# A change to a kernel

A Trainium2 kernel in raw Bass. Each change is traced through the code before it is run; then its result is given, and at the end why.

## The inputs

From the reference program:

~~~python
kernel_name = 'mk_hybrid_d1_jaxref_r8_ac2b22'
~~~

The reference program's inputs, by name, type and shape:

~~~text
L0_attn_a_x: float32 [4, 512, 128]
L0_attn_a_norm_weight: float32 [128]
L0_attn_a_w_qkv: float32 [384, 128]
L0_attn_a_temperature: float32 [8, 1, 1]
L0_attn_a_w_out: float32 [128, 128]
L0_attn_b_W_qkv: float32 [128, 384]
L0_attn_b_b_qkv: float32 [384]
L0_attn_b_W_proj: float32 [128, 128]
L0_attn_b_b_proj: float32 [128]
L0_ffn_router_w: float32 [8, 128]
L0_ffn_actor_w1: float32 [50, 128]
L0_ffn_actor_b1: float32 [50]
L0_ffn_actor_w2: float32 [6, 50]
L0_ffn_actor_b2: float32 [6]
L0_ffn_gate_w: float32 [8, 336, 128]
L0_ffn_up_w: float32 [8, 336, 128]
L0_ffn_down_w: float32 [8, 128, 336]
~~~

## The kernel

This version passes the check below. Parts that the changes do not touch are left out, as marked.

~~~python
from contextlib import ExitStack
import concourse.bass as bass
from concourse import mybir
F32 = mybir.dt.float32
F32R = mybir.dt.float32r
BF16 = mybir.dt.bfloat16
ALU = mybir.AluOpType
ACT = mybir.ActivationFunctionType
AX_X = mybir.AxisListType.X
P = 128
NB = 4
T = 512
NT = T // P
D = 128
H, DH = 8, 16
E, I, CH = 8, 336, 21
KMAX, AH = 6, 50
LN_EPS, RMS_EPS = 1e-5, 1e-6
B_SCALE = 8 ** -0.5 / 10
X10, X25, X85, X95 = (-2.1972245773362196, -1.0986122886681098, 1.7346010553881064, 2.9444389791664403)
LAG = 3
WCH = 3
WCOLS = WCH * P
NSTAGE = 6
NEG = -1e30
C_QKV, C_OUT, C_BQKV, C_BPROJ, C_ROUTER, C_ACTOR = 0, 384, 512, 896, 1024, 1032
C_ALL = C_ACTOR + P
A_STEPS = [(0, "stats"), (1, "xn"), (3, "xT"), (5, "aqk", 0), (6, "aqk", 1), (8, "av"), (9, "asim"), (10, "ass"),
           (11, "ascale"), (13, "asT"), (14, "amax"), (15, "aexp"), (16, "anorm"), (18, "aT"), (20, "aav"), (22, "y")]
B_STEPS = ([(0, "stats"), (1, "xn"), (3, "xT"), (4, "xl"), (6, "bqk", 0), (7, "bqk", 1), (7, "bqkl", 0), (8, "bqkl", 1)]
           + [(10 + 4 * i, "bs", i) for i in range(NT)]
           + [(11 + 4 * i + part, "bsp", i, part) for i in range(NT) for part in range(4)]
           + [(15, "bv"), (17, "bvl"), (27, "bexp")]
           + [(29 + j, "bpl", j) for j in range(NT)] + [(28 + j, "bpT", j) for j in range(NT)]
           + [(32, "bo", 0), (34, "bo", 1), (35, "bol"), (36, "by"), (37, "byx")])
B_EVERY = 22
A_STARTS = (-42, -30, 0, 18)
F_STEPS = [(0, "stats"), (1, "xn"), (3, "xT"), (4, "xl"), (6, "route"), (7, "rexp"), (7, "inner", 0), (8, "inner", 1),
           (9, "rsum"), (10, "rrank"), (10, "tanh"), (11, "gelu"), (13, "act"), (14, "actk"), (16, "sbc")]
SHIFTS = 2
F_AHEAD = 21
TURNS = dict(xT=1, aqk=1, av=1, asim=1, asT=1, aT=1, aav=1, y=1, route=2, act=1, sbc=1, yT=1,
             bqk=1, bv=1, bs=1, bpT=1, bo=1, by=1)
FREED_BY = dict(asim="ascale", asT="amax", act="actk", bpT="bpl", bo="bol", by="byx")
COST = dict(stats=(0, 0, 1.2), xn=(0, 0, 1.1), xT=(.4, .5, 0), xl=(0, 0, .6), aqk=(.9, 1, 0), av=(.9, .5, 0),
            asim=(1.3, 0, 0), ass=(0, 0, .1), ascale=(0, 0, .3), asT=(.1, 0, 0), amax=(0, 0, .5), aexp=(0, 3, 0),
            anorm=(0, 0, .3), aT=(.1, .2, 0), aav=(.9, .5, 0), y=(.9, 0, .6), route=(2, 1.1, .3), rexp=(0, 2.7, 0),
            rsum=(0, 0, 1.3), rrank=(0, 0, 1.1), tanh=(0, .5, 0), gelu=(0, 0, .6), act=(.9, 0, 0), actk=(0, 0, 1.9),
            sbc=(.4, .5, 0), yT=(.4, 0, .6), bqk=(.7, 1, 0), bqkl=(0, 0, .6), bs=(.7, .5, 0), bsp=(0, 0, .9),
            bv=(.7, 0, .6), bvl=(0, 0, 1), bexp=(0, 4.6, 0), bpT=(.4, .5, 0), bpl=(0, 0, .6), bo=(1.3, .3, 0),
            bol=(0, 0, .6), by=(.7, 0, 0), byx=(0, 0, 1.4))
DEBT = 1.0
def thread(kind, b, steps, start):
    norm = ("stats", "xn", "xT", "xl")
    return [start, [(s[0], (s[1], kind, b) if s[1] in norm else (s[1], b) + s[2:])
                    for s in sorted(steps, key=lambda v: v[0])], 0]
def needs(s):
    kind, b = s[0], s[-1] if s[0] in ("stats", "xn", "xT", "xl") else s[1]
    prev = b - 1
    if kind == "stats":
        return {"A": [], "F": [("y", b) if b < NB else ("byx", b - NB)], "B": [("yT", b)]}[s[1]]
    if kind == "xT" and s[1] == "A":
        return [("av", prev)]
    if kind in ("xT", "xl") and s[1] == "B":
        return [("bv", prev)]
    return {"aqk": [("asim", prev)], "av": [("aav", prev)], "aexp": [("aT", prev)], "ascale": [("asT", prev), ("amax", prev)],
            "ass": [("ascale", prev)], "aT": [("aav", prev)], "aav": [("y", prev)], "amax": [("aexp", prev)],
            "bqk": [("bs", prev, NT - 1)], "bs": [("bpT", prev, NT - 1)], "bvl": [("bo", prev, 1)],
            "bv": [("bvl", prev)], "bpT": [("bo", prev, 1)], "bexp": [("byx", prev)], "bo": [("by", prev)],
            "route": [("act", prev)], "rsum": [("actk", prev)], "actk": [("sbc", prev)]}.get(kind, [])
def plan():
    last = CH * 2 * NB
    threads = [thread("F", n, F_STEPS, CH * n - F_AHEAD) for n in range(2 * NB)]
    threads += [[CH * (n + 1) + 3, [(0, ("yT", n))], 0] for n in range(2 * NB - 1)]
    threads += [thread("B", b, B_STEPS, CH + 3 + B_EVERY * b) for b in range(NB)]
    threads += [thread("A", b, A_STEPS, A_STARTS[b]) for b in range(NB)]
    pieces = [("wp", j) for j in range(3 * CH // WCH)]
    steps, done, order = [], set(), {}
    free_after = []
    debt = [0.0, 0.0]
    def ready(s):
# ... lines 82 to 92 left out
        return all(len(free_after) + i < 3 or free_after[len(free_after) + i - 3] in done for i in range(n))
    def add(s):
        steps.append(s)
        done.add(s)
        if s[0] == "stats":
            order[s[1:]] = len(order)
        if s[0] in TURNS and not (s[0] == "bo" and s[2]):
            by = s
            if s[0] == "xT" and s[1] != "A":
                by = ("xl",) + s[1:]
            if s[0] in FREED_BY:
                by = (FREED_BY[s[0]],) + (s[1:2] if s[0] == "bo" else s[1:])
            free_after.extend([by] * TURNS[s[0]])
    for k in range(A_STARTS[0], last):
        if k >= 0:
            if k % CH == 0:
                assert ("sbc", k // CH) in done, k
            add(("gu", k))
            if k >= LAG:
                add(("down", k - LAG))
            if k:
                add(("hl", k - 1))
        if pieces and (k >= 0 or k >= A_STARTS[0] + 5 and len(pieces) > 3 * CH // WCH - NSTAGE):
            add(pieces.pop(0))
        pe = 1.9
        act, dve = debt[0] + 1.0, debt[1] + 1.2
        for th in threads:
            while th[1] and th[0] + th[1][0][0] <= k:
                s = th[1][0][1]
                cost = COST.get(s[0], (0, 0, 0))
                late = k >= 0 and th[2] < SHIFTS and (act + cost[1] > pe + cost[0] + DEBT + (cost[1] > 2) * 3 or dve + cost[2] > pe + cost[0] + DEBT)
                if not ready(s) or late:
                    th[0] += 1
                    th[2] += 1
                    break
                th[1].pop(0)
                add(s)
                pe, act, dve = pe + cost[0], act + cost[1], dve + cost[2]
        debt = [max(0.0, act - pe), max(0.0, dve - pe)]
    assert not any(th[1] for th in threads)
    for s in [("hl", last - 1), *[("down", k) for k in range(last - LAG, last)], ("yT", 2 * NB - 1)]:
        add(s)
    return steps, order
def build(nc, x_d, small_d, gate_d, up_d, down_d, w2_d, cols_d, rows_d, out_d):
    steps, norm_no = plan()
    turn_of = {}
    turns = 0
# ... lines 140 to 148 left out
    with ExitStack() as ctx:
        base = (nc.sbuf_base + 63) // 64 * 64
        cursor = [base]
        def sb(name, shape, dt=F32):
            size = 1
            for n in shape[1:]:
                size *= n
            size = (size * (2 if dt == BF16 else 4) + 31) // 32 * 32
            t = nc.alloc_sbuf_tensor_at(name, shape, dt, offset=cursor[0])
            cursor[0] += size
            return t
        X = sb("X", [P, NB * NT, D])
# ... lines 161 to 163 left out
        raw = sb("raw", [P, C_ALL])
        SWh, SWl = (sb(n, [P, C_ALL - C_BQKV], F32R) for n in ("SWh", "SWl"))
        ident = sb("ident", [P, P])
        w2 = sb("w2", [AH, KMAX + 2])
        cols = sb("cols", [P, 6])
# ... lines 169 to 194 left out
        YT = sb("YT", [P, T])
        sbc = [sb(f"sbc{i}", [P, T]) for i in range(2)]
# ... lines 197 to 204 left out
        oA = sb("oA", [P, T])
        ss, rs = (sb(n, [P, 2]) for n in ("ss", "rs"))
        simT, sim, attn, attnT = (sb(n, [P, P]) for n in ("simT", "sim", "attn", "attnT"))
        qn, amx, ars, ari = (sb(n, [P, 1]) for n in ("qn", "amx", "ars", "ari"))
# ... lines 209 to 216 left out
        Sb = sb("Sb", [P, NT, T])
# ... lines 218 to 220 left out
        bmx = sb("bmx", [P, NT])
        brs = sb("brs", [P, NT])
# ... lines 223 to 226 left out
        bank = [ctx.enter_context(nc.psum_tensor(f"bank{i}", [P, 512], F32)) for i in range(8)]
        OACC = bank[7]
        def sem(name):
            return ctx.enter_context(nc.semaphore(name))
        x_loaded = [sem(f"x_loaded{b}") for b in range(NB)]
        small_loaded = sem("small_loaded")
# ... lines 233 to 236 left out
        dve_did = sem("dve_did")
        etemp_ready = sem("etemp_ready")
        bq_ready = sem("bq_ready")
        wn_ready = sem("wn_ready")
        swh_ready, swl_ready = sem("swh_ready"), sem("swl_ready")
        wh_ready, wl_dve, wl_pool = sem("wh_ready"), sem("wl_dve"), sem("wl_pool")
        stats_ready, rstd_ready, xn_ready, xh_ready = (sem(n) for n in ("stats_ready", "rstd_ready", "xn_ready", "xh_ready"))
        m_full = [sem(f"m_full{i}") for i in range(3)]
        m_free = [sem(f"m_free{i}") for i in range(3)]
        sums_ready, norms_ready, simT_ready, simx_ready, aexp_done, attn_ready = (
            sem(n) for n in ("sums_ready", "norms_ready", "simT_ready", "simx_ready", "aexp_done", "attn_ready"))
        exp8_ready, factor_ready, inner_ready, th_ready, g_ready, sx_ready = (
            sem(n) for n in ("exp8_ready", "factor_ready", "inner_ready", "th_ready", "g_ready", "sx_ready"))
        pr_ready = sem("pr_ready")
        pe_sub = sem("pe_sub")
        g_full, silu_done, u_full, t2_done, a_done = (sem(n) for n in ("g_full", "silu_done", "u_full", "t2_done", "a_done"))
        ahi_done, alo_done, down_done, y_free = (sem(n) for n in ("ahi_done", "alo_done", "down_done", "y_free"))
        qf_ready, qh_ready, qkl_ready, v_ready = (sem(n) for n in ("qf_ready", "qh_ready", "qkl_ready", "v_ready"))
        sp_ready, bexp_done = sem("sp_ready"), sem("bexp_done")
        pth_ready, oth_ready = sem("pth_ready"), sem("oth_ready")
        mk_ready = sem("mk_ready")
        stored = sem("stored")
        def m_bank(t):
            return bank[4 + t % 3]
        def wait_full(eng, t):
            eng.wait_ge(m_full[t % 3], t // 3 + 1)
        def wait_free(eng, t):
            eng.wait_ge(m_free[t % 3], t // 3 + 1)
        def n_free(t):
            return m_free[t % 3]
        def piece_of(j):
            hi, lo = ((WGh, WGl), (WUh, WUl), (WDh, WDl))[j % 3]
            at = slice(j // 3 * WCOLS, j // 3 * WCOLS + WCOLS)
            return (w[:, :, :].rearrange("p c n -> p (c n)")[:, at] for w in (hi, lo))
        block = ctx.enter_context(nc.Block())
        @block.sync
        def _(sp):
            xv = x_d.rearrange("b (i p) c -> p b i c", p=P)
            sp.dma_start(X[:, 0:NT, :], xv[:, 0]).then_inc(x_loaded[0], 16)
            sp.dma_start(raw[:, :], small_d).then_inc(small_loaded, 16)
            sp.dma_start(cols[:, :], cols_d).then_inc(small_loaded, 16)
            sp.dma_start(X[:, NT:2 * NT, :], xv[:, 1]).then_inc(x_loaded[1], 16)
            sp.dma_start(rows[:, :], rows_d.partition_broadcast(P)).then_inc(rows_loaded, 16)
            sp.dma_start(w2[:, 0:KMAX], w2_d).then_inc(small_loaded, 16)
            for s in steps:
                if s[0] == "wp":
                    j = s[1]
                    if j >= NSTAGE:
                        i = j - NSTAGE
                        sp.wait_ge(wl_pool if i % 3 == 2 else wl_dve, i // 3 + 1 if i % 3 == 2 else i // 3 * 2 + i % 3 + 1)
                    at = j // 3 * WCOLS
                    sp.dma_start(stage[j % NSTAGE][:, :], (gate_d, up_d, down_d)[j % 3][:, at:at + WCOLS])\
# ... lines 289 to 292 left out
            for b in range(NB):
                wait_free(sp, turn_of["yT", NB + b])
                sp.dma_start(out_d.rearrange("b (i p) c -> p b i c", p=P)[:, b], X[:, NT * b:NT * b + NT, :])\
                  .then_inc(stored, 16)
            sp.wait_ge(stored, 16 * NB)
        @block.gpsimd
        def _(pool):
            did = [0]
            def chain(ins):
                did[0] += 1
                ins.then_inc(pool_did, 1)
                pool.wait_ge(pool_did, did[0])
            def head_mask():
                for e in range(H):
                    own = hmask[:, e * DH:e * DH + DH]
                    chain(pool.memset(own, 0.0))
                    chain(pool.affine_select(out=own, in_=own, compare_op=ALU.is_ge, fill=NEG, base=-e * DH,
                                             pattern=[[0, DH]], channel_multiplier=1))
                    r = pool.affine_select(out=own, in_=own, compare_op=ALU.is_ge, fill=NEG, base=e * DH + DH - 1,
                                           pattern=[[0, DH]], channel_multiplier=-1)
                r.then_inc(consts_ready, 1)
# ... lines 314 to 318 left out
            for s in steps:
                kind = s[0]
                if kind == "stats":
                    _, what, b = s
                    seq = norm_no[what, b]
                    if seq == 0:
                        pool.wait_ge(consts_ready, 1)
                    pool.wait_ge(stats_ready, seq + 1)
                    mv, rt, rstd = mvs[seq % 2], rts[seq % 2], rstds[seq % 2]
                    if seq >= 2:
                        pool.wait_ge(xn_ready, seq - 1)
                    by, more = (1.0 + RMS_EPS, RMS_EPS * LN_EPS) if what == "A" else (1.0, LN_EPS)
                    chain(pool.tensor_scalar(rt[:, :], mv[:, :, 1], by, more, ALU.mult, ALU.add))
# ... lines 332 to 334 left out
                if kind == "ass":
                    b = s[1]
                    pool.wait_ge(sums_ready, b + 1)
                    if b:
                        wait_free(pool, turn_of["asT", b - 1])
                    pool.tensor_tensor(rs[:, :], ss[:, :], nhalf[:, 0:2], ALU.pow).then_inc(norms_ready, 1)
                if kind == "wp" and s[1] % 3 == 2:
                    j = s[1]
                    pool.wait_ge(wh_ready, j + 1)
                    hi, lo = piece_of(j)
                    pool.tensor_tensor(lo, stage[j % NSTAGE][:, :], hi.bitcast(F32), ALU.subtract).then_inc(wl_pool, 1)
                if kind == "inner" and s[2] == 0:
                    wait_free(pool, turn_of["route", s[1]] + 1)
                    pool.tensor_scalar(hq[:, :], hq[:, :], 0.044715, 1.0, ALU.mult, ALU.add).then_inc(factor_ready, 1)
                if kind == "inner" and s[2] == 1:
                    pool.wait_ge(factor_ready, s[1] + 1)
                    pool.tensor_tensor(hq[:, :], hq[:, :], xa[:, :], ALU.mult).then_inc(inner_ready, 1)
                if kind == "gu":
                    k = s[1]
                    pool.wait_ge(t2_done, k + 1)
                    pool.wait_ge(silu_done, k + 1)
                    pool.tensor_tensor(t2[k % 3][:, :], t2[k % 3][:, :], sl[k % 2][:, :], ALU.mult).then_inc(a_done, 1)
        @block.scalar
        def _(act):
            act.wait_ge(small_loaded, 48)
            act.activation(etemp[:, :], cols[:, 5:6], ACT.Exp).then_inc(etemp_ready, 1)
            act.activation(SWh[:, :], raw[:, C_BQKV:C_ALL], ACT.Copy).then_inc(swh_ready, 1)
            act.activation(bq[:, :], cols[:, 1:2], ACT.Copy, scale=B_SCALE).then_inc(bq_ready, 1)
            for s in steps:
                kind = s[0]
                if kind == "xT":
# ... lines 366 to 368 left out
                    if what == "A":
                        if b:
                            wait_full(act, turn_of["av", b - 1])
                        act.activation(xaT[:, :], m_bank(t)[:, :], ACT.Copy).then_inc(n_free(t), 1)
                        continue
                    if what == "F" and b >= 2:
                        act.wait_ge(u_full, CH * (b - 1))
                    if what == "B" and b:
                        wait_full(act, turn_of["bv", b - 1])
                    dst = xhF[b % 2] if what == "F" else xhS
                    act.activation(dst[:, :], m_bank(t)[:, :], ACT.Copy).then_inc(xh_ready, 1)
                if kind == "aqk":
                    _, b, j = s
# ... lines 382 to 386 left out
                    act.activation(sq[:, 2 * j:2 * j + 2, :, :], tiles, ACT.Square)
                    act.activation(qk[:, 2 * j:2 * j + 2, :, :], tiles, ACT.Copy).then_inc(n_free(t), 1)
                if kind == "av":
                    b = s[1]
                    t = turn_of[s]
                    wait_full(act, t)
                    if b:
                        wait_full(act, turn_of["aav", b - 1])
                    act.activation(vT[:, :], m_bank(t)[:, :], ACT.Copy).then_inc(n_free(t), 1)
                if kind == "aexp":
                    b = s[1]
                    act.wait_ge(simx_ready, b + 1)
                    if b:
                        wait_full(act, turn_of["aT", b - 1])
                    act.activation(attn[:, :], sim[:, :], ACT.Exp, bias=amx[:, 0:1], accum_out=ars[:, 0:1])\
                       .then_inc(aexp_done, 1)
                if kind == "aT":
                    b = s[1]
                    t = turn_of[s]
                    wait_full(act, t)
                    act.activation(attnT[:, :], m_bank(t)[:, 0:P], ACT.Copy).then_inc(n_free(t), 1)
                if kind == "aav":
                    b = s[1]
                    t = turn_of[s]
                    wait_full(act, t)
                    if b:
                        wait_full(act, turn_of["y", b - 1])
                    act.activation(oA[:, :], m_bank(t)[:, :], ACT.Copy).then_inc(n_free(t), 1)
                if kind == "wp":
                    j = s[1]
                    act.wait_ge(stage_loaded[j % NSTAGE], 16 * (j // NSTAGE + 1))
                    hi, _lo = piece_of(j)
                    act.activation(hi, stage[j % NSTAGE][:, :], ACT.Copy).then_inc(wh_ready, 1)
                if kind == "rexp":
                    act.wait_ge(pe_sub, s[1] + 1)
                    act.activation(pe_[:, :, :], pe_[:, :, :], ACT.Exp).then_inc(exp8_ready, 1)
                if kind == "route":
                    n = s[1]
# ... lines 425 to 429 left out
                    act.activation(hq[:, :], m_bank(t + 1)[0:AH, :], ACT.Square, bias=cols[0:AH, 4:5])\
                       .then_inc(n_free(t + 1), 1)
                if kind == "tanh":
                    n = s[1]
                    act.wait_ge(inner_ready, n + 1)
                    act.activation(hq[:, :], hq[:, :], ACT.Tanh, scale=0.7978845608028654).then_inc(th_ready, 1)
                if kind == "sbc":
                    n = s[1]
                    t = turn_of[s]
                    wait_full(act, t)
                    if n >= 2:
                        act.wait_ge(t2_done, CH * (n - 1))
                    act.activation(sbc[n % 2][:, :], m_bank(t)[:, :], ACT.Copy).then_inc(n_free(t), 1)
                if kind == "gu":
                    k = s[1]
# ... lines 445 to 448 left out
                if kind == "hl":
                    k = s[1]
                    act.wait_ge(a_done, k + 1)
                    if k >= 2:
                        act.wait_ge(down_done, k - 1)
                    act.activation(ah[k % 2][:, :], t2[k % 3][:, :], ACT.Copy).then_inc(ahi_done, 1)
                if kind == "down" and s[1] % CH == CH - 1:
                    n = s[1] // CH
                    act.wait_ge(down_done, CH * (n + 1))
                    if n:
                        wait_full(act, turn_of["yT", n - 1])
                    act.activation(YT[:, :], OACC[:, :], ACT.Copy).then_inc(y_free, 1)
                if kind == "bqk":
                    _, b, j = s
# ... lines 463 to 473 left out
                    else:
                        act.activation(full[:, :], m_bank(t)[:, :], ACT.Identity, bias=cols[:, 2:3]).then_inc(qf_ready, 1)
                    act.wait_ge(qf_ready, 2 * b + j + 1)
                    act.activation(hi[:, :], full[:, :], ACT.Copy).then_inc(n_free(t), 1)
                if kind == "bs":
                    _, b, i = s
                    t = turn_of[s]
                    wait_full(act, t)
                    if b:
                        wait_full(act, turn_of["bpT", b - 1, NT - 1])
                    act.activation(Sb[:, i, :], m_bank(t)[:, :], ACT.Copy).then_inc(n_free(t), 1)
                if kind == "bexp":
                    b = s[1]
                    for i in range(NT):
                        act.wait_ge(sp_ready, NT * b + i + 1)
                        act.activation(Sb[:, i, :], Sb[:, i, :], ACT.Exp, bias=bmx[:, i:i + 1],
                                       accum_out=brs[:, i:i + 1]).then_inc(bexp_done, 1)
                if kind == "bpT":
                    _, b, j = s
                    t = turn_of[s]
                    wait_full(act, t)
                    if b:
                        wait_full(act, turn_of["bo", b - 1, 0])
                    act.activation(PTh[:, j, :], m_bank(t)[:, :], ACT.Copy).then_inc(pth_ready, 1)
                if kind == "bo" and s[2] == 1:
                    b = s[1]
                    t = turn_of["bo", b, 0]
                    wait_full(act, t)
                    if b:
                        wait_full(act, turn_of["by", b - 1])
                    act.activation(oTh[:, :], m_bank(t)[:, :], ACT.Copy).then_inc(oth_ready, 1)
        @block.vector
        def _(dve):
            did = [0]
            def chain(ins):
                did[0] += 1
                ins.then_inc(dve_did, 1)
                dve.wait_ge(dve_did, did[0])
# ... lines 512 to 518 left out
            for s in steps:
                kind = s[0]
                if kind == "stats":
# ... lines 522 to 529 left out
                    mv = mvs[seq % 2]
                    if seq:
                        dve.wait_ge(stats_ready, seq)
                    for i in range(NT):
                        r = dve.bn_stats(bst[:, i, :], X[:, NT * q + i, :])
                    chain(r)
                    for i in range(NT):
                        r = dve.bn_aggr(mv[:, i, :], bst[:, i, :])
                    r.then_inc(stats_ready, 1)
                    if seq == 0:
                        dve.wait_ge(small_loaded, 48)
                        dve.tensor_scalar(raw[:, 0:384], raw[:, 0:384], cols[:, 0:1], None, ALU.mult).then_inc(wn_ready, 1)
                        dve.wait_ge(wn_ready, 1)
                        dve.wait_ge(swh_ready, 1)
                        dve.tensor_tensor(SWl[:, :], raw[:, C_BQKV:C_ALL], SWh[:, :].bitcast(F32), ALU.subtract)\
                           .then_inc(swl_ready, 1)
                if kind == "xn":
                    _, what, b = s
                    q = b % NB
                    seq = norm_no[what, b]
                    mv, rstd, xn = mvs[seq % 2], rstds[seq % 2], xns[seq % 2]
                    if seq >= 2:
                        wait_full(dve, xT_turn[seq - 2])
                    dve.wait_ge(rstd_ready, seq + 1)
                    for i in range(NT):
                        r = dve.tensor_scalar(xn[:, i, :], X[:, NT * q + i, :], mv[:, i, 0:1], rstd[:, i:i + 1],
                                              ALU.subtract, ALU.mult)
                    r.then_inc(xn_ready, 1)
                if kind == "xl":
                    _, what, b = s
                    t = turn_of["xT", what, b]
                    dst, hi = (xlF[b % 2], xhF[b % 2]) if what == "F" else (xlS, xhS)
                    dve.wait_ge(xh_ready, split_no[what, b] + 1)
                    if what == "B" and b:
                        wait_full(dve, turn_of["bv", b - 1])
                    dve.tensor_tensor(dst[:, :], m_bank(t)[:, :], hi[:, :].bitcast(F32), ALU.subtract).then_inc(n_free(t), 1)
                if kind == "wp" and s[1] % 3 != 2:
                    j = s[1]
                    dve.wait_ge(wh_ready, j + 1)
                    hi, lo = piece_of(j)
                    dve.tensor_tensor(lo, stage[j % NSTAGE][:, :], hi.bitcast(F32), ALU.subtract).then_inc(wl_dve, 1)
                if kind == "ass":
                    b = s[1]
                    t = turn_of["asim", b]
                    wait_full(dve, t)
                    if b:
                        dve.wait_ge(norms_ready, b)
                    dve.tensor_scalar(ss[:, :], m_bank(t)[:, P:P + 2], 1e-24, None, ALU.max).then_inc(sums_ready, 1)
                if kind == "ascale":
                    b = s[1]
                    t = turn_of["asim", b]
                    dve.wait_ge(norms_ready, b + 1)
                    if b == 0:
                        dve.wait_ge(etemp_ready, 1)
                    dve.tensor_tensor(qn[:, :], rs[:, 1:2], etemp[:, 0:1], ALU.mult)
                    dve.tensor_scalar(simT[:, :], m_bank(t)[:, 0:P], rs[:, 0:1], None, ALU.mult).then_inc(n_free(t), 1)
                if kind == "amax":
                    b = s[1]
                    t = turn_of["asT", b]
                    if b == 0:
                        dve.wait_ge(consts_ready, 2)
                    else:
                        dve.wait_ge(aexp_done, b)
                    wait_full(dve, t)
                    dve.scalar_tensor_tensor(sim[:, :], m_bank(t)[:, 0:P], qn[:, 0:1], hmask[:, :], ALU.mult, ALU.add)\
                       .then_inc(n_free(t), 1)
                    wait_free(dve, t)
                    dve.tensor_reduce(amx[:, 0:1], sim[:, :], AX_X, ALU.max, negate=True).then_inc(simx_ready, 1)
                if kind == "anorm":
                    b = s[1]
                    dve.wait_ge(aexp_done, b + 1)
                    chain(dve.reciprocal(ari[:, :], ars[:, :]))
                    dve.tensor_scalar(attn[:, :], attn[:, :], ari[:, 0:1], None, ALU.mult).then_inc(attn_ready, 1)
                if kind in ("y", "yT"):
                    t = turn_of[s]
                    q = s[1] % NB
                    wait_full(dve, t)
                    xs = X[:, NT * q:NT * q + NT, :].rearrange("p i d -> p (i d)")
                    dve.tensor_tensor(xs, m_bank(t)[:, :], xs, ALU.add).then_inc(n_free(t), 1)
                if kind == "route":
                    n = s[1]
                    t = turn_of[s]
# ... lines 612 to 614 left out
                    dve.tensor_tensor(pe_[:, :, :], lg, p4[:, 0].unsqueeze(2).to_broadcast([P, NT, E]),
                                      ALU.subtract).then_inc(pe_sub, 1)
                    dve.wait_ge(pe_sub, n + 1)
                    dve.tensor_copy(p4[:, 5], p4[:, 0]).then_inc(n_free(t), 1)
                if kind == "rsum":
                    n = s[1]
# ... lines 621 to 635 left out
                if kind == "gelu":
                    n = s[1]
                    dve.wait_ge(th_ready, n + 1)
                    dve.scalar_tensor_tensor(hq[:, :], hq[:, :], 1.0, xa[:, :], ALU.add, ALU.mult).then_inc(g_ready, 1)
                if kind == "actk":
                    n = s[1]
# ... lines 642 to 646 left out
                    dve.scalar_tensor_tensor(al_[:, :, :], lg, 0.5,
                                             rows[:, 256:262].unsqueeze(1).to_broadcast([P, NT, KMAX]),
                                             ALU.mult, ALU.add).then_inc(n_free(t), 1)
                    wait_free(dve, t)
                    chain(dve.tensor_scalar(al_[:, :, :], al_[:, :, :], 30.0, -30.0, ALU.min, ALU.max))
                    chain(dve.tensor_reduce(p4[:, 3], al_[:, :, :], AX_X, ALU.max))
                    chain(dve.tensor_tensor(av_[:, :, :], al_[:, :, :], p4[:, 3].unsqueeze(2).to_broadcast([P, NT, KMAX]), ALU.is_ge))
                    chain(dve.scalar_tensor_tensor(av_[:, :, :], av_[:, :, :], -16.0, kidx[:, :, :], ALU.mult, ALU.add))
                    chain(dve.tensor_reduce(p4[:, 4], av_[:, :, :], AX_X, ALU.min))
                    chain(dve.scalar_tensor_tensor(rk[:, :, :], rk[:, :, :], -16.0,
                                                   p4[:, 4].unsqueeze(2).to_broadcast([P, NT, E]), ALU.add, ALU.is_lt))
                    if n:
                        wait_full(dve, turn_of["sbc", n - 1])
                    dve.tensor_tensor(sx[:, :, :, :], rk[:, :, :].unsqueeze(3).to_broadcast([P, NT, E, P // E]),
                                      pr[:, :, :].unsqueeze(3).to_broadcast([P, NT, E, P // E]), ALU.mult).then_inc(sx_ready, 1)
                if kind == "gu":
                    k = s[1]
                    if k % CH == 0:
                        wait_free(dve, turn_of["sbc", k // CH])
                    dve.wait_ge(u_full, k + 1)
                    if k >= 3:
                        dve.wait_ge(alo_done, k - 2)
                    dve.tensor_tensor(t2[k % 3][:, :], bank[2 + k % 2][:, :], sbc[k // CH % 2][:, :],
                                      ALU.mult).then_inc(t2_done, 1)
                if kind == "hl":
                    k = s[1]
# ... lines 673 to 675 left out
                    dve.tensor_tensor(alo[k % 2][:, :], t2[k % 3][:, :], ah[k % 2][:, :].bitcast(F32),
                                      ALU.subtract).then_inc(alo_done, 1)
                if kind == "bqkl":
                    _, b, j = s
                    wait_free(dve, turn_of["bqk", b, j])
                    full, hi, lo = ((qF, qh, ql), (kF, kh, kl))[j]
                    dve.tensor_tensor(lo[:, :], full[:, :], hi[:, :].bitcast(F32), ALU.subtract).then_inc(qkl_ready, 1)
                if kind == "bv":
                    b = s[1]
                    t = turn_of[s]
                    wait_full(dve, t)
                    dve.tensor_tensor(vF[:, :, :], m_bank(t)[:, :].rearrange("p (i d) -> p i d", d=D),
                                      rows[:, 0:P].unsqueeze(1).to_broadcast([P, NT, D]), ALU.add).then_inc(n_free(t), 1)
                if kind == "bvl":
                    b = s[1]
                    wait_free(dve, turn_of["bv", b])
                    if b:
                        wait_full(dve, turn_of["bo", b - 1, 0])
                    chain(dve.tensor_copy(vh[:, :, :], vF[:, :, :]))
                    dve.tensor_tensor(vl[:, :, :], vF[:, :, :], vh[:, :, :].bitcast(F32), ALU.subtract).then_inc(v_ready, 1)
                if kind == "bsp":
                    _, b, i, part = s
                    x_ = Sb[:, i, :]
                    step_no = 3 * (NT * b + i)
                    if part == 0:
                        wait_free(dve, turn_of["bs", b, i])
                        dve.tensor_scalar(mk[0][:, :], x_, X10 / 10, 2.0, ALU.is_ge, ALU.mult)
                        chain(dve.tensor_scalar(mk[1][:, :], x_, X25 / 10, 7.0, ALU.is_ge, ALU.mult))
                        dve.tensor_tensor(mk[0][:, :], mk[0][:, :], mk[1][:, :], ALU.add).then_inc(mk_ready, 1)
                    if part == 1:
                        dve.tensor_scalar(mk[2][:, :], x_, X85 / 10, 5.0, ALU.is_gt, ALU.mult)
                        chain(dve.tensor_scalar(mk[3][:, :], x_, X95 / 10, 5.0, ALU.is_gt, ALU.mult))
                        dve.tensor_tensor(mk[2][:, :], mk[2][:, :], mk[3][:, :], ALU.add).then_inc(mk_ready, 1)
                    if part == 2:
                        dve.wait_ge(mk_ready, step_no + 2)
                        chain(dve.tensor_tensor(mk[0][:, :], mk[0][:, :], mk[2][:, :], ALU.add))
                        dve.scalar_tensor_tensor(x_, mk[0][:, :], 1.0, x_, ALU.add, ALU.mult).then_inc(mk_ready, 1)
                    if part == 3:
                        dve.wait_ge(mk_ready, step_no + 3)
                        dve.tensor_reduce(bmx[:, i:i + 1], x_, AX_X, ALU.max, negate=True).then_inc(sp_ready, 1)
                if kind == "bpl":
                    _, b, j = s
                    t = turn_of["bpT", b, j]
                    dve.wait_ge(pth_ready, NT * b + j + 1)
                    if b:
                        wait_full(dve, turn_of["bo", b - 1, 0])
                    dve.tensor_tensor(PTl[:, j, :], m_bank(t)[:, :], PTh[:, j, :].bitcast(F32), ALU.subtract).then_inc(n_free(t), 1)
                    if j == 0:
                        dve.reciprocal(bri[:, :], brs[:, :])
                if kind == "bol":
                    b = s[1]
                    t = turn_of["bo", b, 0]
                    dve.wait_ge(oth_ready, b + 1)
                    dve.tensor_tensor(oTl[:, :], m_bank(t)[:, :], oTh[:, :].bitcast(F32), ALU.subtract).then_inc(n_free(t), 1)
                if kind == "byx":
                    b = s[1]
# ... lines 732 to 737 left out
                    xs = X[:, NT * b:NT * b + NT, :]
                    dve.tensor_tensor(xs, xs, bt[:, :, :], ALU.add).then_inc(n_free(t), 1)
        @block.tensor
        def _(pe):
            def turn(t):
                if t >= 3:
                    wait_free(pe, t - 3)
                return m_bank(t)
            def three(out, lh, ll, rh, rl, start=True, stop=True):
                pe.matmul(out, lh, rh, start=start, stop=False)
                pe.matmul(out, lh, rl, start=False, stop=False)
                return pe.matmul(out, ll, rh, start=False, stop=stop)
            def swide(c, n):
                return SWh[:, c - C_BQKV:c - C_BQKV + n], SWl[:, c - C_BQKV:c - C_BQKV + n]
            pe.wait_ge(consts_ready, 1)
            for s in steps:
# ... lines 754 to 763 left out
                if kind == "aqk":
                    _, b, j = s
                    t = turn_of[s]
                    if b == 0:
                        pe.wait_ge(wn_ready, 1)
                    wait_free(pe, turn_of["xT", "A", b])
                    m = turn(t)
# ... lines 771 to 791 left out
                    r.then_inc(m_full[t % 3], 1)
                if kind == "asT":
                    b = s[1]
                    t = turn_of[s]
                    wait_free(pe, turn_of["asim", b])
                    pe.transpose(turn(t)[:, 0:P], simT[:, :], ident[:, :]).then_inc(m_full[t % 3], 1)
                if kind == "aT":
                    b = s[1]
                    t = turn_of[s]
                    pe.wait_ge(attn_ready, b + 1)
                    pe.transpose(turn(t)[:, 0:P], attn[:, :], ident[:, :]).then_inc(m_full[t % 3], 1)
                if kind == "aav":
                    b = s[1]
                    t = turn_of[s]
                    wait_free(pe, turn_of["aT", b])
                    pe.matmul(turn(t)[:, :], attnT[:, :], vT[:, :], start=True, stop=True).then_inc(m_full[t % 3], 1)
                if kind == "y":
                    b = s[1]
                    t = turn_of[s]
                    wait_free(pe, turn_of["aav", b])
                    m = turn(t)
                    for i in range(NT):
# ... lines 814 to 816 left out
                if kind == "route":
                    n = s[1]
                    t = turn_of[s]
                    if n == 0:
                        pe.wait_ge(swl_ready, 1)
                    wait_free(pe, turn_of["xT", "F", n])
                    xh, xl = xhF[n % 2], xlF[n % 2]
# ... lines 824 to 931 left out
def kernel(L0_attn_a_x, L0_attn_a_norm_weight, L0_attn_a_w_qkv, L0_attn_a_temperature, L0_attn_a_w_out,
# ... lines 933 to 955 left out
    def hidden_cols(w):
        return np.ascontiguousarray(a(w).reshape(E, CH, 16, D).transpose(3, 1, 0, 2).reshape(D, CH * P))
# ... lines 958 to 968 left out
    args = [nc.dram_tensor(f"in_{n}", v.shape, F32, kind="ExternalInput").ap() for n, v in arrays.items()]
    args.append(nc.dram_tensor("out", arrays["x"].shape, F32, kind="ExternalOutput").ap())
# ... lines 971 to 974 left out
~~~

## The check

Each version is built for the chip and then run in the instruction-level simulator with its race detector on. The run must end, and the outputs must be finite and agree with the reference within bounds. A version can fail by a data race, a semaphore race, a deadlock, NaN or inf, wrong values, a read of memory that it has not written, or a refusal by the build. The simulator fills memory that was never written with NaN and refuses most reads of bytes that still belong to an earlier tile. The race detector takes semaphore waits and drains, with what follows from them, as order. Queue order serves between TensorE's matmuls and transposes, except in the row-tile case below; on another engine it does not order a compute instruction's write after an earlier compute instruction's read, whatever the distance. It also counts as data races, when nothing orders them, two engines on one PSUM bank and 32-partition quadrant, reads included; two matmuls from different row tiles of one tiling mode into one bank and quadrant; and two Pool instructions in which different Q7 cores both read or both write the same 16 partitions, the cores being counted from each operand's start partition. A wait on an engine's compute instruction covers its earlier compute instructions. Most reads of SBUF or PSUM bytes last written under another tensor's name are refused, padding included.

## Change 1, to the kernel above

~~~diff
--- before.py
+++ after.py
@@ -26,28 +26,30 @@
 C_QKV, C_OUT, C_BQKV, C_BPROJ, C_ROUTER, C_ACTOR = 0, 384, 512, 896, 1024, 1032
 C_ALL = C_ACTOR + P
 A_STEPS = [(0, "stats"), (1, "xn"), (3, "xT"), (5, "aqk", 0), (6, "aqk", 1), (8, "av"), (9, "asim"), (10, "ass"),
-           (11, "ascale"), (13, "asT"), (14, "amax"), (15, "aexp"), (16, "anorm"), (18, "aT"), (20, "aav"), (22, "y")]
+           (11, "ascale"), (13, "asT"), (14, "amax"), (15, "aexp"), (17, "aT"), (19, "aav"), (21, "y")]
+BEXP_AT = ((15, 0), (19, 1), (23, 2), (27, 3))
 B_STEPS = ([(0, "stats"), (1, "xn"), (3, "xT"), (4, "xl"), (6, "bqk", 0), (7, "bqk", 1), (7, "bqkl", 0), (8, "bqkl", 1)]
            + [(10 + 4 * i, "bs", i) for i in range(NT)]
            + [(11 + 4 * i + part, "bsp", i, part) for i in range(NT) for part in range(4)]
-           + [(15, "bv"), (17, "bvl"), (27, "bexp")]
-           + [(29 + j, "bpl", j) for j in range(NT)] + [(28 + j, "bpT", j) for j in range(NT)]
-           + [(32, "bo", 0), (34, "bo", 1), (35, "bol"), (36, "by"), (37, "byx")])
-B_EVERY = 22
+           + [(15, "bv"), (17, "bvl"), *[(at, "bexp", i) for at, i in BEXP_AT]]
+           + [(30 + j, "bpl", j) for j in range(NT)] + [(29 + j, "bpT", j) for j in range(NT)]
+           + [(32, "bo", 0), (34, "bo", 1), (35, "bol"), (37, "by"), (38, "byx")])
+B_EVERY = 21
 A_STARTS = (-42, -30, 0, 18)
 F_STEPS = [(0, "stats"), (1, "xn"), (3, "xT"), (4, "xl"), (6, "route"), (7, "rexp"), (7, "inner", 0), (8, "inner", 1),
            (9, "rsum"), (10, "rrank"), (10, "tanh"), (11, "gelu"), (13, "act"), (14, "actk"), (16, "sbc")]
-SHIFTS = 2
+GU_AFTER = {("tanh", 0): 0, ("act", 0): 1}
+SHIFTS = 1
 F_AHEAD = 21
 TURNS = dict(xT=1, aqk=1, av=1, asim=1, asT=1, aT=1, aav=1, y=1, route=2, act=1, sbc=1, yT=1,
              bqk=1, bv=1, bs=1, bpT=1, bo=1, by=1)
 FREED_BY = dict(asim="ascale", asT="amax", act="actk", bpT="bpl", bo="bol", by="byx")
 COST = dict(stats=(0, 0, 1.2), xn=(0, 0, 1.1), xT=(.4, .5, 0), xl=(0, 0, .6), aqk=(.9, 1, 0), av=(.9, .5, 0),
             asim=(1.3, 0, 0), ass=(0, 0, .1), ascale=(0, 0, .3), asT=(.1, 0, 0), amax=(0, 0, .5), aexp=(0, 3, 0),
-            anorm=(0, 0, .3), aT=(.1, .2, 0), aav=(.9, .5, 0), y=(.9, 0, .6), route=(2, 1.1, .3), rexp=(0, 2.7, 0),
+            aT=(.1, .2, .1), aav=(.9, .5, 0), y=(.9, 0, .6), route=(2, 1.1, .3), rexp=(0, 2.7, 0),
             rsum=(0, 0, 1.3), rrank=(0, 0, 1.1), tanh=(0, .5, 0), gelu=(0, 0, .6), act=(.9, 0, 0), actk=(0, 0, 1.9),
             sbc=(.4, .5, 0), yT=(.4, 0, .6), bqk=(.7, 1, 0), bqkl=(0, 0, .6), bs=(.7, .5, 0), bsp=(0, 0, .9),
-            bv=(.7, 0, .6), bvl=(0, 0, 1), bexp=(0, 4.6, 0), bpT=(.4, .5, 0), bpl=(0, 0, .6), bo=(1.3, .3, 0),
+            bv=(.7, 0, .6), bvl=(0, 0, 1), bexp=(0, 1.2, 0), bpT=(.4, .5, 0), bpl=(0, 0, .6), bo=(1.3, .3, 0),
             bol=(0, 0, .6), by=(.7, 0, 0), byx=(0, 0, 1.4))
 DEBT = 1.0
 def thread(kind, b, steps, start):
@@ -66,7 +68,7 @@
     return {"aqk": [("asim", prev)], "av": [("aav", prev)], "aexp": [("aT", prev)], "ascale": [("asT", prev), ("amax", prev)],
             "ass": [("ascale", prev)], "aT": [("aav", prev)], "aav": [("y", prev)], "amax": [("aexp", prev)],
             "bqk": [("bs", prev, NT - 1)], "bs": [("bpT", prev, NT - 1)], "bvl": [("bo", prev, 1)],
-            "bv": [("bvl", prev)], "bpT": [("bo", prev, 1)], "bexp": [("byx", prev)], "bo": [("by", prev)],
+            "bv": [("bvl", prev)], "bpT": [("bo", prev, 1)], "bexp": [("byx", prev), ("bsp", b, s[-1], 3)], "bo": [("by", prev)],
             "route": [("act", prev)], "rsum": [("actk", prev)], "actk": [("sbc", prev)]}.get(kind, [])
 def plan():
     last = CH * 2 * NB
@@ -103,11 +105,17 @@
             if s[0] in FREED_BY:
                 by = (FREED_BY[s[0]],) + (s[1:2] if s[0] == "bo" else s[1:])
             free_after.extend([by] * TURNS[s[0]])
-    for k in range(A_STARTS[0], last):
-        if k >= 0:
-            if k % CH == 0:
-                assert ("sbc", k // CH) in done, k
-            add(("gu", k))
+    k = A_STARTS[0] - 1
+    while k < last - 1:
+        if k + 1 < 0 or (k + 1) % CH or ("sbc", (k + 1) // CH) in done:
+            k += 1
+        else:
+            for th in threads:
+                th[0] -= 1
+        if k >= 0 and ("um", k) not in done:
+            if k >= 2:
+                add(("gu", k))
+            add(("um", k))
             if k >= LAG:
                 add(("down", k - LAG))
             if k:
@@ -127,6 +135,8 @@
                     break
                 th[1].pop(0)
                 add(s)
+                if s in GU_AFTER:
+                    add(("gu", GU_AFTER[s]))
                 pe, act, dve = pe + cost[0], act + cost[1], dve + cost[2]
         debt = [max(0.0, act - pe), max(0.0, dve - pe)]
     assert not any(th[1] for th in threads)
@@ -243,8 +253,8 @@
         stats_ready, rstd_ready, xn_ready, xh_ready = (sem(n) for n in ("stats_ready", "rstd_ready", "xn_ready", "xh_ready"))
         m_full = [sem(f"m_full{i}") for i in range(3)]
         m_free = [sem(f"m_free{i}") for i in range(3)]
-        sums_ready, norms_ready, simT_ready, simx_ready, aexp_done, attn_ready = (
-            sem(n) for n in ("sums_ready", "norms_ready", "simT_ready", "simx_ready", "aexp_done", "attn_ready"))
+        sums_ready, norms_ready, simT_ready, simx_ready, aexp_done, ari_ready = (
+            sem(n) for n in ("sums_ready", "norms_ready", "simT_ready", "simx_ready", "aexp_done", "ari_ready"))
         exp8_ready, factor_ready, inner_ready, th_ready, g_ready, sx_ready = (
             sem(n) for n in ("exp8_ready", "factor_ready", "inner_ready", "th_ready", "g_ready", "sx_ready"))
         pr_ready = sem("pr_ready")
@@ -349,7 +359,7 @@
                 if kind == "inner" and s[2] == 1:
                     pool.wait_ge(factor_ready, s[1] + 1)
                     pool.tensor_tensor(hq[:, :], hq[:, :], xa[:, :], ALU.mult).then_inc(inner_ready, 1)
-                if kind == "gu":
+                if kind == "um":
                     k = s[1]
                     pool.wait_ge(t2_done, k + 1)
                     pool.wait_ge(silu_done, k + 1)
@@ -411,7 +421,8 @@
                     wait_full(act, t)
                     if b:
                         wait_full(act, turn_of["y", b - 1])
-                    act.activation(oA[:, :], m_bank(t)[:, :], ACT.Copy).then_inc(n_free(t), 1)
+                    act.wait_ge(ari_ready, b + 1)
+                    act.activation(oA[:, :], m_bank(t)[:, :], ACT.Copy, scale=ari[:, 0:1]).then_inc(n_free(t), 1)
                 if kind == "wp":
                     j = s[1]
                     act.wait_ge(stage_loaded[j % NSTAGE], 16 * (j // NSTAGE + 1))
@@ -483,11 +494,10 @@
                         wait_full(act, turn_of["bpT", b - 1, NT - 1])
                     act.activation(Sb[:, i, :], m_bank(t)[:, :], ACT.Copy).then_inc(n_free(t), 1)
                 if kind == "bexp":
-                    b = s[1]
-                    for i in range(NT):
-                        act.wait_ge(sp_ready, NT * b + i + 1)
-                        act.activation(Sb[:, i, :], Sb[:, i, :], ACT.Exp, bias=bmx[:, i:i + 1],
-                                       accum_out=brs[:, i:i + 1]).then_inc(bexp_done, 1)
+                    _, b, i = s
+                    act.wait_ge(sp_ready, NT * b + i + 1)
+                    act.activation(Sb[:, i, :], Sb[:, i, :], ACT.Exp, bias=bmx[:, i:i + 1],
+                                   accum_out=brs[:, i:i + 1]).then_inc(bexp_done, 1)
                 if kind == "bpT":
                     _, b, j = s
                     t = turn_of[s]
@@ -536,13 +546,6 @@
                     for i in range(NT):
                         r = dve.bn_aggr(mv[:, i, :], bst[:, i, :])
                     r.then_inc(stats_ready, 1)
-                    if seq == 0:
-                        dve.wait_ge(small_loaded, 48)
-                        dve.tensor_scalar(raw[:, 0:384], raw[:, 0:384], cols[:, 0:1], None, ALU.mult).then_inc(wn_ready, 1)
-                        dve.wait_ge(wn_ready, 1)
-                        dve.wait_ge(swh_ready, 1)
-                        dve.tensor_tensor(SWl[:, :], raw[:, C_BQKV:C_ALL], SWh[:, :].bitcast(F32), ALU.subtract)\
-                           .then_inc(swl_ready, 1)
                 if kind == "xn":
                     _, what, b = s
                     q = b % NB
@@ -555,6 +558,13 @@
                         r = dve.tensor_scalar(xn[:, i, :], X[:, NT * q + i, :], mv[:, i, 0:1], rstd[:, i:i + 1],
                                               ALU.subtract, ALU.mult)
                     r.then_inc(xn_ready, 1)
+                    if seq == 0:
+                        dve.wait_ge(small_loaded, 48)
+                        dve.tensor_scalar(raw[:, 0:384], raw[:, 0:384], cols[:, 0:1], None, ALU.mult).then_inc(wn_ready, 1)
+                        dve.wait_ge(wn_ready, 1)
+                        dve.wait_ge(swh_ready, 1)
+                        dve.tensor_tensor(SWl[:, :], raw[:, C_BQKV:C_ALL], SWh[:, :].bitcast(F32), ALU.subtract)\
+                           .then_inc(swl_ready, 1)
                 if kind == "xl":
                     _, what, b = s
                     t = turn_of["xT", what, b]
@@ -595,11 +605,12 @@
                        .then_inc(n_free(t), 1)
                     wait_free(dve, t)
                     dve.tensor_reduce(amx[:, 0:1], sim[:, :], AX_X, ALU.max, negate=True).then_inc(simx_ready, 1)
-                if kind == "anorm":
+                if kind == "aT":
                     b = s[1]
                     dve.wait_ge(aexp_done, b + 1)
-                    chain(dve.reciprocal(ari[:, :], ars[:, :]))
-                    dve.tensor_scalar(attn[:, :], attn[:, :], ari[:, 0:1], None, ALU.mult).then_inc(attn_ready, 1)
+                    if b:
+                        wait_free(dve, turn_of["aav", b - 1])
+                    dve.reciprocal(ari[:, :], ars[:, :]).then_inc(ari_ready, 1)
                 if kind in ("y", "yT"):
                     t = turn_of[s]
                     q = s[1] % NB
@@ -659,7 +670,7 @@
                         wait_full(dve, turn_of["sbc", n - 1])
                     dve.tensor_tensor(sx[:, :, :, :], rk[:, :, :].unsqueeze(3).to_broadcast([P, NT, E, P // E]),
                                       pr[:, :, :].unsqueeze(3).to_broadcast([P, NT, E, P // E]), ALU.mult).then_inc(sx_ready, 1)
-                if kind == "gu":
+                if kind == "um":
                     k = s[1]
                     if k % CH == 0:
                         wait_free(dve, turn_of["sbc", k // CH])
@@ -798,7 +809,7 @@
                 if kind == "aT":
                     b = s[1]
                     t = turn_of[s]
-                    pe.wait_ge(attn_ready, b + 1)
+                    pe.wait_ge(aexp_done, b + 1)
                     pe.transpose(turn(t)[:, 0:P], attn[:, :], ident[:, :]).then_inc(m_full[t % 3], 1)
                 if kind == "aav":
                     b = s[1]
~~~

### Trace

1. The diff, hunk by hunk.
- Constants: `anorm` goes, A steps after it move up one, `bexp` splits into four at 15, 19, 23, 27, the B tail moves, `B_EVERY` is 21, `SHIFTS` is 1, `GU_AFTER` is new, `COST` changes.
- `needs`: `bexp` also needs `("bsp", b, s[-1], 3)`.
- `plan`: a `while` loop that can hold `k` replaces the assert; `um` splits from `gu`; `gu` 0 and 1 follow `tanh` 0 and `act` 0.
- Semaphores: `attn_ready` is replaced by `ari_ready`.
- Pool and DVE: the `t2` products move to `um`.
- ACT: the `oA` copy takes `scale=ari[:, 0:1]` and waits; `bexp` handles one `i` per step.
- DVE: the `raw`/`SWl` block moves from `stats` to `xn`; `aT` computes `ari` alone.
- PE: `aT` waits for `aexp_done`.

2. Mathematics of the late normalisation. `pe.matmul(turn(t)[:, :], attnT[:, :], vT[:, :]` gives attn @ vT, so output partition p is attention row p. `ars` is the sum along row p, and `ari[:, 0:1]` scales partition p of the product. Scaling a row before or after the product is the same. The exponentials are at most 1, so nothing overflows. The Trainium skill on ScalarE allows a `[128,1]` pointer operand as scale, SBUF or PSUM input, so the operand is legal. `ari` is fp32 and written by DVE under that name.

3. Waits that left with `anorm`. The old chain ran reciprocal, `attn_ready`, PE transpose, `m_full`, then the next `aexp`. Does the next `aexp` still follow the read of `ars`? For b=1, ACT waits `simx_ready` >= 2, incremented by DVE's reduction in `amax` 1. The reciprocal of b=0 sits at step `aT` 0, nominally -42+17 = -25; `amax` 1 is at -30+14 = -16. Later gaps are wider (30 and 18 between starts). The reciprocal is earlier on DVE, and a wait on the reduction covers it.

4. Buffer `attn`: ACT writes it, PE reads it after `pe.wait_ge(aexp_done, b + 1)`, and the next `aexp` waits for `turn_of["aT", b - 1]` to be full. DVE no longer touches it. Both directions are ordered.

5. Buffer `ari`: for b=1 DVE first runs `wait_free(dve, turn_of["aav", b - 1])`, which the scaled copy increments. ACT waits `ari_ready` >= 1, 2, 3, 4 for b=0..3. A cycle between them would need `aav` b-1 after `aT` b, yet `needs("aT")` holds `("aav", prev)`. No cycle arises.

6. Moved `raw`/`SWl` block. It runs once, after `xn` of sequence 0, with its waits for `small_loaded` 48, `wn_ready` and `swh_ready`. `xn` waits on Pool's rstd, which needs neither weight result. PE waits `wn_ready` at `aqk` 0 and `swl_ready` at `route` 0, both later steps, so they are reachable.

7. `bexp` per row block. The thread gives `("bexp", b, i)`, so `_, b, i = s` fits. The four waits for b=0 are `sp_ready` 1, 2, 3, 4; for b=3 they are 13..16. The part-3 reductions sit at 14, 18, 22, 26, before 15, 19, 23, 27. `bexp_done` still counts 16. Each touches its own `Sb[:, i, :]`; DVE works on another i meanwhile.

8. Does `bexp` of b=1 overwrite `brs` before the previous reciprocal reads it? That read is at `bpl` j=0, offset 30. `bs` 0 of the next batch needs `("bpT", prev, 3)`, offset 32 of the previous thread, so `bpl` 0 is already placed. The next `bsp` 0 part 3 follows `bs` 0 on DVE, and ACT waits for its `sp_ready`. The read is covered.

9. Early `gu`. F0 starts at -21, so `tanh` is near -11 and `act` near -8. Pieces 0..5 start at k=-37, six of them, and hold chunks 0..2. `gu` 0 and 1 use banks 0, 2 and 1, 3 and `sl[0]`, `sl[1]`, all distinct, and `sbc` is needed only in `um`. Chunk 2 comes after `um` 0 and 1. DVE's `um` waits `u_full` k+1 and for `sbc`; Pool waits `t2_done` and `silu_done`. The ACT and PE bodies of `gu` are left out (partly); their step order relative to consumers remains valid.

10. The hold. `bexp` needs `byx` of the previous batch: nominally 15+21 = 36 against 38, so each B thread after the first slips at least two. `byx` is then at least at 62, 85, 108, 131. F7 starts at 132, since F threads are visited first, and its `sbc` lands at 148 or later; k=147 needs it, so at least two holds occur around k=146. A hold lowers every thread start.

11. Effect on `yT` 6, start 150. With two holds it is due at k=148, while `("down", 146)` is added at k=149. Were it placed first, PE would wait for `y_free`, which ACT gives only after down 146: a deadlock. Whether `ready` blocks `yT` until that down is in `done` lies in its left-out lines; `needs` gives an empty list. The printed lines do not settle this.

12. Other threads under a hold. F's xT waits for `u_full` of chunks already placed. `("um", k) not in done` stops duplicates, and the remaining B and A threads move together. The final assert finds all threads emptied if they are due by then; F7 must end before k=147 by the hold condition itself.

13. Weighing. No access in the printed engine code is left unordered. The riskiest new access is the `ars` overwrite, closed by the `simx_ready` wait behind the reciprocal. The residual risk is a deadlock through an early `yT` 6 if `ready` has no check for it. A pass is the likelier forecast, because no fault is shown in full.

Verdict before the run: it passes the check (chance of passing: 70 in 100).

### Result

The version deadlocked.

~~~text
DeadlockException: Deadlock detected!
simulate(): machine quiescent with 6 timeline(s) still parked — deadlock:
  Core 0: PE waits for ACT, ACT waits for PE.
  Core 0: PE is stuck at I-7246 (EventSemaphore, just before kernel.py:890): y_free (Sem155) is 6 and must be >= 7. ACT I-2266 (Activation, kernel.py:471) would add 1, but comes 7 instructions after I-2256, where ACT is stuck; 1 more instruction would add to it.
  Core 0: ACT is stuck at I-2256 (EventSemaphore, just before kernel.py:459): g_full (Sem147) is 148 and must be >= 149. PE I-7254 (Matmult, kernel.py:760) would add 1, but comes 7 instructions after I-7246, where PE is stuck; 19 more instructions would add to it.
  Core 0: DVE is stuck at I-4396 (TensorTensor, kernel.py:619): m_full0 (Sem127) is 46 and must be >= 47. PE I-7250 (Matmult, kernel.py:890) would add 1, but comes 4 instructions after I-7246, where PE is stuck.
  Core 0: SP is stuck at I-203 (DMACopy, kernel.py:305): m_free0 (Sem130) is 46 and must be >= 47. DVE I-4396 (TensorTensor, kernel.py:619) would add 1, but DVE is stuck at it.
  Core 0: PL is stuck at I-870 (EventSemaphore, just before kernel.py:366): t2_done (Sem150) is 148 and must be >= 149. DVE I-4399 (TensorTensor, kernel.py:680) would add 1, but comes 2 instructions after I-4396, where DVE is stuck; 19 more instructions would add to it.
~~~

## Trying a fix

Step 11 found this fault: PE waits at `yT` 6 for `y_free` 7, while ACT waits for `g_full` 149, ahead of its copy at `("down", 146)`. The holds moved `yT` too early; `needs` must tie it to its batch's last `down`, however many holds occur.

~~~diff
--- before.py
+++ after.py
@@ -70,4 +70,5 @@
             "bqk": [("bs", prev, NT - 1)], "bs": [("bpT", prev, NT - 1)], "bvl": [("bo", prev, 1)],
             "bv": [("bvl", prev)], "bpT": [("bo", prev, 1)], "bexp": [("byx", prev), ("bsp", b, s[-1], 3)], "bo": [("by", prev)],
+            "yT": [("down", CH * (b + 1) - 1)],
             "route": [("act", prev)], "rsum": [("actk", prev)], "actk": [("sbc", prev)]}.get(kind, [])
 def plan():
~~~

`yT` 6 is now placed at k=149 at the earliest, after `("down", 146)`, so ACT's copy precedes it in the step list. Earlier `yT` steps passed their waits, so their places should stay. The left-out `ready` likely tests every entry of `needs` against `done`; that is one risk. Another is a race in the tail, which the deadlock hid. The `u_full` wait of F's xT keeps its slack of four holds. Chance of passing: 90 in 100.

The patched version passed the check.

The pass confirms that `yT` placed after its batch's last `down` removes the deadlock, and that no race was hidden in the tail; the patched version was not run on a chip. The try guessed that the left-out `ready` reads this entry of `needs`; the pass bears it out. The patch cures the fault and gives up no part of the change. Another place to mend would be `th[0] -= 1`, which lowers every thread.

## Why change 1 failed

The deciding rule, from the code and the message: a wait must not stand, on its own engine, ahead of an instruction that its signal depends on. Here ACT's copy at `("down", 146)` first waits for `down_done`, which PE's own down 146 gives, and PE has `yT` 6 ahead of that down. A wait placed early causes no deadlock where the signal depends on nothing behind it. Before the change `k` was never held, so a start of 21*7+3 = 150 kept `yT` 6 at least one trip behind `("down", 146)`. A chip would hang too; the Trainium skill on debugging hangs lists unsatisfiable semaphore waits as a cause.

The trace in hindsight. Step 11 found the exact cycle, then left it: "The printed lines do not settle this." Step 13 turned that into a pass. The printed `needs` is where step dependencies are listed, and it returns an empty list for `yT`. The old plan needed no entry for it. The new hold can use up that slack, so a guard elsewhere should not have been assumed.

Step 11 reckoned with two holds, the least number that step 10 allows, and that gives k=148. The message puts `yT` 6 before `gu` 148 on PE, so it was placed at k=147 or earlier, after at least three holds. Either count deadlocks.

Step 9 says that the first six pieces hold chunks 0..2. With `WCH = 3` and `j // 3`, they hold 0..5. The conclusion there is unaffected. Step 13's "no fault is shown in full" understates steps 10 and 11, which together gave the order of events.

To carry over. When a static planner gains a hold that moves thread starts relative to fixed steps, recompute the slack of every step that was ordered only by its start number, and look for its signaller in the dependency table.
